# A change to a kernel

A Trainium2 kernel in Tile for eight cores. Each change is traced through the code before it is run; then its result is given, and at the end why.

## The inputs

From the reference program:

~~~python
kernel_name = 'mk_hybrid_d1_jaxref_r8_50ffb7'
~~~

The reference program's inputs, by name, type and shape, before any split over the cores:

~~~text
L0_attn_a_x: bfloat16 [16, 256, 128]
L0_attn_a_Wq: bfloat16 [128, 128]
L0_attn_a_Wk: bfloat16 [128, 128]
L0_attn_a_Wv: bfloat16 [128, 128]
L0_attn_a_Wo: bfloat16 [128, 128]
L0_attn_a_bo: bfloat16 [128]
L0_attn_a_rel_emb: bfloat16 [32, 16]
L0_attn_b_Wq: bfloat16 [128, 1024]
L0_attn_b_Wkv: bfloat16 [128, 2048]
L0_attn_b_Wout: bfloat16 [1024, 128]
L0_attn_b_bout: bfloat16 [128]
L0_ffn_gate_w: bfloat16 [16, 128]
L0_ffn_Wg: bfloat16 [16, 256, 128]
L0_ffn_Wu: bfloat16 [16, 256, 128]
L0_ffn_Wd: bfloat16 [16, 128, 256]
L0_ffn_Ws_g: bfloat16 [256, 128]
L0_ffn_Ws_u: bfloat16 [256, 128]
L0_ffn_Ws_d: bfloat16 [128, 256]
~~~

## The kernel

This version passes the check below.

~~~python
import math
from contextlib import nullcontext
import ml_dtypes
import numpy as np
import concourse.bass as bass
from concourse import mybir
from concourse.ap import AP
F32 = mybir.dt.float32
BF = mybir.dt.bfloat16
FH = mybir.dt.float16
FR = mybir.dt.float32r
U32 = mybir.dt.uint32
ACTF = mybir.ActivationFunctionType
OP = mybir.AluOpType
AX = mybir.AxisListType
PSUM = bass.MemoryType.PSUM
NEG = -1.0e30
def input_shard_spec():
    return {"L0_attn_a_x": (("core_a", "core_b", "hbm"), None, None)}
def _const_arrays():
    cols = {}
    parts = []
    pos = 0
    def put(name, a):
        nonlocal pos
        full = np.zeros((128, a.shape[1]), np.float32)
        full[: a.shape[0]] = a
        cols[name] = (pos, a.shape[1])
        parts.append(full)
        pos += a.shape[1]
    put("ident", np.eye(128, dtype=np.float32))
    put("rev", np.eye(128, dtype=np.float32)[::-1])
    split = pos
    p = np.arange(128)
    put("triu", (p[:, None] <= p[None, :]).astype(np.float32))
    e = np.arange(16)
    put("wmask", np.tile((e[None, None, :] == 4 * np.arange(4)[None, :, None] + (p // 32)[:, None, None]).reshape(128, 64), (1, 1)).astype(np.float32))
    put("slot", np.tile(np.repeat(np.arange(1, 33, dtype=np.float32), 16)[None, :], (128, 1)))
    pair = (p % 32) // 2
    inv = 1.0 / 10000.0 ** (np.arange(0, 32, 2, dtype=np.float64) / 32)
    ang = np.arange(256)[None, :] * inv[pair][:, None]
    put("cos", np.cos(ang))
    put("sin", np.sin(ang) * np.where(p % 2 == 0, -1.0, 1.0)[:, None])
    n = np.arange(384) - 127
    nn = np.maximum(n, 1).astype(np.float32)
    large = 16 + (np.log(nn / np.float32(16)).astype(np.float32) / np.float32(math.log(8.0)) * np.float32(16)).astype(np.int32)
    bucket = np.where(n < 16, np.maximum(n, 0), np.minimum(large, 31))
    oh = np.zeros((33, 384), np.float32)
    for m in range(384):
        if n[m] >= 0:
            oh[bucket[m], m] = 1.0
        else:
            oh[32, m] = NEG
    return np.concatenate(parts, axis=1).astype(ml_dtypes.bfloat16), cols, split, oh.astype(ml_dtypes.bfloat16)
def chain(*gens):
    for g in gens:
        yield from g
def drive(*streams):
    todo = [[t, n, g] for n, (t, g) in enumerate(streams)]
    while todo:
        cur = min(todo, key=lambda e: (e[0], e[1]))
        try:
            cur[0] += next(cur[2])
        except StopIteration:
            todo.remove(cur)
class Gen:
    def __init__(self, tc, ins, outs, pools):
        self.tc, self.nc, self.ins, self.outs = tc, tc.nc, ins, outs
        self.per, self.wk, self.sm, self.ps2, self.ps1, ps0 = pools
        bank = ps0.tile([128, 512], F32, name="bank")
        self.misc = [bank[:, 96 * b : 96 * b + 96] for b in range(2)]
    def mm(self, *a, **k):
        self.last_mm = self.nc.tensor.matmul(*a, **k).ins
        return self.last_mm
    def cst(self, name, rows=128):
        o, w = self.cols[name]
        return self.ct[0:rows, o : o + w]
    def setup(self):
        nc, per, ins = self.nc, self.per, self.ins
        arr, self.cols, cut, buck = _const_arrays()
        xb = per.tile([128, 4, 128], BF, name="xb")
        xs = ins["L0_attn_a_x"][:].rearrange("b (s p) d -> p b s d", p=128)
        self.ct = per.tile([128, arr.shape[1]], BF, name="ct")
        tab = nc.inline_tensor(arr, name="cst_tab")
        btab = nc.inline_tensor(buck, name="cst_bucket")
        bk = per.tile([33, 384], BF, name="bk")
        rel = per.tile([33, 16], BF, name="rel")
        nc.vector.memset(rel[:], 1.0)
        wa = per.tile([128, 4, 128], BF, name="wa")
        self.wa = wa
        nc.sync.dma_start(out=bk[:], in_=btab[:])
        nc.scalar.dma_start(out=rel[0:32, :], in_=ins["L0_attn_a_rel_emb"][:])
        nc.sync.dma_start(out=xb[:, 0:2, :], in_=xs[:, 0])
        nc.sync.dma_start(out=xb[:, 2:4, :], in_=xs[:, 1])
        nc.scalar.dma_start(out=self.ct[:, 0:cut], in_=tab[:, 0:cut])
        nc.scalar.dma_start(out=wa[:, 1, :], in_=ins["L0_attn_a_Wk"][:])
        nc.scalar.dma_start(out=wa[:, 0, :], in_=ins["L0_attn_a_Wq"][:])
        nc.scalar.dma_start(out=wa[:, 2, :], in_=ins["L0_attn_a_Wv"][:])
        self.xb = xb
        self.rot_mark = None
        self.x = [per.tile([128, 2, 128], F32, name=f"x{b}") for b in range(2)]
        self.den = per.tile([128, 136], F32, name="den")
        self.ones = per.tile([128, 128], BF, name="ones")
        nc.vector.memset(self.ones[:], 1.0)
        self.warm = per.tile([128, 512], BF, name="warm")
        nc.vector.memset(self.warm[:], 1.0)
        self.mhalf = per.tile([128, 2], F32, name="mhalf")
        nc.vector.memset(self.mhalf[:], -0.5)
        self.onesf = per.tile([16, 128], F32, name="onesf")
        nc.vector.memset(self.onesf[:], 1.0)
        self.va = []
        for b in range(2):
            v = per.tile([128, 2, 16, 18], FH, name=f"va{b}")
            nc.vector.memset(v[:], 1.0)
            self.va.append(v)
        self.vb = []
        for b in range(2):
            v = per.tile([128, 2, 16, 65], FH, name=f"vb{b}")
            nc.gpsimd.memset(v[:, :, :, 64:65], 1.0)
            self.vb.append(v)
        self.wkm = per.tile([128, 4, 128], BF, name="wkm")
        nc.vector.memset(self.wkm[:], 0.0)
        for k in range(4):
            nc.vector.tensor_copy(
                self.wkm[:, k].rearrange("p (g k e) -> p g k e", g=4, k=4)[:, :, k, :],
                wa[:, 1, :].rearrange("p (g k e) -> p g k e", g=4, k=4)[:, :, k, :],
            )
        pt = self.ps1.tile([128, 512], F32, name="pj")
        self.mm(pt[0:16, 0:384], lhsT=rel[:], rhs=bk[:], start=True, stop=True)
        tb = per.tile([16, 384], BF, name="tb")
        nc.scalar.copy(tb[:], pt[0:16, 0:384])
        junk = self.ps1.tile([128, 512], F32, name="pj")
        for _ in range(8):
            self.mm(junk[:], lhsT=self.ones[:], rhs=self.warm[:], start=True, stop=True)
        scr = nc.dram_tensor("toeplitz", [16, 384], BF)
        nc.sync.dma_start(out=scr[:], in_=tb[:])
        self.tp = per.tile([128, 16, 256], BF, name="tp")
        for k in range(4):
            nc.sync.dma_start(out=self.tp[:, k:16:4, :], in_=AP(scr, 384 * k, [[1, 128], [384 * 4, 4], [1, 256]]))
        nc.sync.dma_start(out=wa[:, 3, :], in_=ins["L0_attn_a_Wo"][:])
        bias = per.tile([128, 2, 128], BF, name="bias")
        nc.sync.dma_start(out=bias[:, 0, :], in_=ins["L0_attn_a_bo"][:].rearrange("(o d) -> o d", o=1).to_broadcast([128, 128]))
        nc.sync.dma_start(out=bias[:, 1, :], in_=ins["L0_attn_b_bout"][:].rearrange("(o d) -> o d", o=1).to_broadcast([128, 128]))
        self.bias = bias
        def transposed(name, src, rows, cols):
            t = per.tile([128, cols // 128, rows], BF, name=name)
            nc.sync.dma_start_transpose(out=t[:], in_=src)
            return t
        nc.sync.dma_start(out=self.ct[:, cut:], in_=tab[:, cut:])
        self.gwT = transposed("gwT", ins["L0_ffn_gate_w"][:], 16, 128)
        self.wsg = transposed("wsg", ins["L0_ffn_Ws_g"][:], 256, 128)
        self.wsu = transposed("wsu", ins["L0_ffn_Ws_u"][:], 256, 128)
        self.wg = transposed("wg", ins["L0_ffn_Wg"][:].rearrange("e f d -> (e f) d"), 4096, 128)
        self.wu = transposed("wu", ins["L0_ffn_Wu"][:].rearrange("e f d -> (e f) d"), 4096, 128)
        self.wsd = transposed("wsd", ins["L0_ffn_Ws_d"][:], 128, 256)
        self.wd = transposed("wd", ins["L0_ffn_Wd"][:].rearrange("e d f -> (e d) f"), 2048, 256)
        wq = per.tile([128, 1024], BF, name="wq")
        nc.sync.dma_start(out=wq[:], in_=ins["L0_attn_b_Wq"][:])
        wkv = per.tile([128, 2048], BF, name="wkv")
        nc.sync.dma_start(out=wkv[:], in_=ins["L0_attn_b_Wkv"][:])
        self.wo = per.tile([128, 8, 128], BF, name="wo")
        nc.sync.dma_start(out=self.wo[:], in_=ins["L0_attn_b_Wout"][:].rearrange("(c p) d -> p c d", p=128))
        self.wqk = (wq, wkv)
        self.wv = wkv
    def consts_a(self):
        nc, per = self.nc, self.per
        self.identf = per.tile([128, 128], F32, name="identf")
        nc.vector.tensor_copy(self.identf[:], self.cst("ident"))
    def consts_late(self):
        nc, per = self.nc, self.per
        self.woa = per.tile([128, 128], F32, name="woa")
        nc.gpsimd.tensor_copy(self.woa[:], self.wa[:, 3, :])
        self.identh = per.tile([128, 128], FH, name="identh")
        nc.gpsimd.tensor_copy(self.identh[:], self.cst("ident"))
        self.gwf = per.tile([128, 16], F32, name="gwf")
        self.mean = per.tile([128, 128], BF, name="mean")
        nc.gpsimd.memset(self.mean[:], 1.0 / 128)
    def gate_weights(self):
        nc = self.nc
        with self.tc.issue_after(self.mark):
            pt = self.ps1.tile([128, 512], F32, name="pj")
            self.mm(pt[:, 0:16], lhsT=self.mean[:], rhs=self.gwT[:, 0, :], start=True, stop=True)
        nc.vector.tensor_tensor(self.gwf[:], self.gwT[:, 0, :], pt[:, 0:16], OP.subtract)
    def rope_weights(self):
        nc, per = self.nc, self.per
        self.wrot = per.tile([128, 2, 3, 512], BF, name="wrot")
        with self.tc.issue_after(self.rs_mark):
            self.rope_copies()
    def rope_copies(self):
        nc = self.nc
        for i, w in enumerate(self.wqk):
            w4 = w[:, 0:1024].rearrange("p (h v r two) -> p h v r two", h=16, v=2, two=2)
            o = self.wrot[:, i].rearrange("p v (h r two) -> p v h r two", h=16, two=2)
            nc.gpsimd.tensor_copy(o[:, 0], w4[:, :, 0])
            nc.gpsimd.tensor_copy(o[:, 1, :, :, 0], w4[:, :, 0, :, 1])
            nc.gpsimd.tensor_copy(o[:, 1, :, :, 1], w4[:, :, 0, :, 0])
            nc.gpsimd.tensor_copy(o[:, 2], w4[:, :, 1])
    def load_x(self, b):
        self.nc.vector.tensor_copy(self.x[b][:], self.xb[:, 2 * b : 2 * b + 2, :])
    def stats(self, b, mult=1.0):
        nc, sm = self.nc, self.sm
        x = self.x[b]
        st = sm.tile([128, 2, 6], F32, name="st")
        mv = sm.tile([128, 2, 2], F32, name="mv")
        for s in range(2):
            d = nc.vector.bn_stats(out=st[:, s, :], in_=x[:, s, :])
        for s in range(2):
            d = nc.vector.bn_aggr(out=mv[:, s, :], in_=st[:, s, :])
        ve = sm.tile([128, 2], F32, name="ve")
        nc.vector.tensor_scalar(ve[:], mv[:, :, 1], scalar1=1e-5, scalar2=mult, op0=OP.add, op1=OP.mult)
        rs = sm.tile([128, 2], F32, name="rs")
        d = nc.gpsimd.tensor_tensor(rs[:], ve[:], self.mhalf[:], OP.pow)
        return mv, rs
    def norm(self, b, dtype, mult=1.0, eng=None, st=None):
        nc, wk = self.nc, self.wk
        x = self.x[b]
        mv, rs = st or self.stats(b, mult)
        xn = wk.tile([128, 2, 128], dtype, name="xn" if dtype == F32 else "xnh")
        for s in range(2):
            (eng or nc.vector).tensor_scalar(xn[:, s, :], x[:, s, :], scalar1=mv[:, s, 0:1], scalar2=rs[:, s : s + 1], op0=OP.subtract, op1=OP.mult)
        return xn
    def flip(self, xn):
        pt = self.ps1.tile([128, 512], F32, name="pj")
        for s in range(2):
            self.nc.tensor.transpose(pt[:, s * 128 : s * 128 + 128], in_=xn[:, s, :], identity=self.identf[:])
        return pt[:, 0:256]
    def transpose_to(self, dst, srcs, copy, dtype=BF):
        pt = self.ps1.tile([128, 1024], dtype, name="pj")
        n = len(srcs) * 128
        for i, s in enumerate(srcs):
            self.nc.tensor.transpose(pt[:, i * 128 : i * 128 + 128], in_=s, identity=self.identh[:] if dtype == FH else self.cst("ident"))
        copy(dst, pt[:, 0:n])
    def row_max_neg(self, mx):
        nc = self.nc
        nm = self.sm.tile([128, 2, 16], BF, name="nm")
        nc.vector.tensor_scalar(nm[:], mx[:], scalar1=-1.0, scalar2=None, op0=OP.mult)
        pt = self.ps1.tile([128, 1024], BF, name="pj")
        for qt in range(2):
            nc.tensor.transpose(pt[0:16, qt * 128 : qt * 128 + 128], in_=nm[:, qt, :], identity=self.cst("ident"))
        o = self.wk.tile([128, 256], BF, name="nmT")
        nc.vector.memset(o[:], 0.0)
        nc.vector.tensor_copy(o[0:16, :], pt[0:16, 0:256])
        return o
    def pick(self, h):
        return self.cst("ident")[:, h : h + 1].to_broadcast([128, 128])
    def check(self, flag):
        nc, sm = self.nc, self.sm
        cl = self.wk.tile([128, 136], F32, name="cl", tag="den")
        nc.vector.tensor_scalar(cl[:, 0:64], self.den[:, 0:64], scalar1=1e-25, scalar2=1e3, op0=OP.max, op1=OP.min)
        nc.vector.tensor_scalar(cl[:, 64:136], self.den[:, 64:136], scalar1=1e-25, scalar2=1e25, op0=OP.max, op1=OP.min)
        nc.vector.tensor_tensor(cl[:], cl[:], self.den[:], OP.not_equal)
        nc.vector.tensor_reduce(out=flag, in_=cl[:], axis=AX.X, op=OP.max)
    def agree(self, flags, flag):
        nc, sm = self.nc, self.sm
        bad = sm.tile([128, 1], BF, name="bad")
        nc.vector.tensor_reduce(out=bad[:], in_=flags, axis=AX.X, op=OP.max)
        pt = self.ps1.tile([128, 512], F32, name="pj")
        self.mm(pt[0:1, 0:1], lhsT=bad[:], rhs=self.ones[:, 0:1], start=True, stop=True)
        nc.vector.tensor_copy(flag, pt[0:1, 0:1])
    def bias_a(self, sc, h0, mark=None):
        nc = self.nc
        rev = self.cst("rev")
        with self.tc.issue_after(mark) if mark else nullcontext():
            for gg in range(2):
                h = h0 + 4 * gg
                self.mm(sc[:, gg, 0:256], lhsT=rev, rhs=self.tp[:, h, :], start=True, stop=False, skip_group_check=True)
                self.mm(sc[:, gg, 256:384], lhsT=rev, rhs=self.tp[:, h, 0:128], start=False, stop=False, skip_group_check=True)
    def attn_a(self, b, safe):
        nc, wk, sm = self.nc, self.wk, self.sm
        x, va = self.x[b], self.va[b]
        xT = self.flip(self.norm(b, F32, mult=8 ** 0.5))
        hi = wk.tile([128, 256], BF, name="hi")
        lo = wk.tile([128, 256], BF, name="lo")
        nc.scalar.copy(hi[:], xT)
        nc.vector.tensor_tensor(lo[:], xT, hi[:], OP.subtract)
        hl = (hi, lo)
        yield 3.5
        pq = self.ps1.tile([128, 512], F32, name="pj")
        for k in range(2):
            self.mm(pq[:, 0:256], lhsT=self.wa[:, 0, :], rhs=hl[k][:], start=k == 0, stop=k == 1)
        qT = wk.tile([128, 256], FR, name="qT")
        nc.vector.tensor_copy(qT[:], pq[:, 0:256])
        pk = self.ps2.tile([128, 4, 256], F32, name="sc")
        for t in range(4):
            for k in range(2):
                last = self.mm(pk[:, t, :], lhsT=self.wkm[:, t, :], rhs=hl[k][:], start=k == 0, stop=k == 1)
        self.mark = last
        pv = self.ps1.tile([128, 512], F32, name="pj")
        for s in range(2):
            for kk in range(2):
                self.mm(pv[:, s * 128 : s * 128 + 128], lhsT=hl[kk][:, s * 128 : s * 128 + 128], rhs=self.wa[:, 2, :], start=kk == 0, stop=kk == 1)
        pv4 = pv[:, 0:256].rearrange("p (s h e) -> p s h e", s=2, h=16)
        nc.scalar.activation(va[:, :, :, 0:8], pv4, ACTF.Copy, scale=8 ** 0.25)
        nc.vector.scalar_tensor_tensor(out=va[:, :, :, 8:16], in0=pv4, scalar=8 ** 0.25, in1=va[:, :, :, 0:8], op0=OP.mult, op1=OP.subtract)
        km = wk.tile([128, 4, 256], FR, name="km")
        for half in range(2):
            nc.scalar.copy(km[:, 2 * half : 2 * half + 2], pk[:, 2 * half : 2 * half + 2])
        yield 2.0 + (4.0 if b else 0.0)
        rev = self.cst("rev")
        nmT = None
        if safe:
            mx = sm.tile([128, 2, 16], F32, name="mx")
            for qt in range(2):
                nk = 128 * (qt + 1)
                for k in range(4):
                    for gp in range(2):
                        sc = self.ps2.tile([128, 2, 512], F32, name="sc")
                        for gg in range(2):
                            g = 2 * gp + gg
                            h = 4 * g + k
                            for kt in range(qt + 1):
                                o = (qt - kt) * 128
                                self.mm(sc[:, gg, kt * 128 : kt * 128 + 128], lhsT=self.tp[:, h, o : o + 128], rhs=rev, start=True, stop=False, skip_group_check=True)
                                self.mm(sc[:, gg, kt * 128 : kt * 128 + 128], lhsT=qT[32 * g : 32 * g + 32, qt * 128 : qt * 128 + 128], rhs=km[32 * g : 32 * g + 32, k, kt * 128 : kt * 128 + 128], start=False, stop=True, skip_group_check=True)
                        h0 = 8 * gp + k
                        nc.vector.tensor_reduce(out=mx[:, qt, h0 : h0 + 5 : 4], in_=sc[:, :, 0:nk], axis=AX.X, op=OP.max)
            nmT = self.row_max_neg(mx)
        pT = wk.tile([128, 16, 384], FH, name="pTa", tag="pT")
        av = []
        def weigh(k, gp):
            if not av:
                av.extend(self.ps1.tile([128, 512], F32, name="pj") for _ in range(2))
            for h in (8 * gp + k, 8 * gp + k + 4):
                for qt in range(2):
                    for kt in range(qt + 1):
                        o = qt * 128 if kt == 0 else 256
                        self.mm(av[qt][:, h * 18 : h * 18 + 17], lhsT=pT[:, h, o : o + 128], rhs=va[:, kt, h, 0:17], start=kt == 0, stop=kt == qt, skip_group_check=True)
        for k in range(4):
            for gp in range(2):
                sc = self.ps2.tile([128, 2, 512], F32, name="sc")
                h0 = 8 * gp + k
                if k == 0:
                    self.bias_a(sc, h0, self.mark)
                else:
                    self.bias_a(sc, h0)
                for gg in range(2):
                    h = h0 + 4 * gg
                    if safe:
                        self.mm(sc[:, gg, 0:256], lhsT=self.pick(h), rhs=nmT[:], start=False, stop=False, skip_group_check=True)
                        self.mm(sc[:, gg, 256:384], lhsT=self.pick(h), rhs=nmT[:, 128:256], start=False, stop=False, skip_group_check=True)
                for kt in range(2):
                    for gg in range(2):
                        r = 32 * (2 * gp + gg)
                        o = sc[:, gg, 0:256] if kt == 0 else sc[:, gg, 256:384]
                        last = self.mm(o, lhsT=km[r : r + 32, k, kt * 128 : kt * 128 + 128], rhs=qT[r : r + 32, kt * 128 : 256], start=False, stop=kt == 1, skip_group_check=True)
                nc.scalar.activation(pT[:, h0 : h0 + 5 : 4, :], sc[:, :, 0:384], ACTF.Exp)
                self.mark = last
                if (k, gp) != (0, 0):
                    weigh(k if gp else k - 1, 1 - gp)
                yield 0.9
        nc.gpsimd.tensor_tensor(x[:], x[:], self.bias[:, 0:1, :].to_broadcast([128, 2, 128]), OP.add)
        rl = self.den[:, b * 32 : b * 32 + 32].rearrange("p (q h o) -> p q h o", q=2, o=1)
        at = wk.tile([128, 2, 128], F32, name="at")
        weigh(3, 1)
        for qt in range(2):
            av4 = av[qt][:, 0:288].rearrange("p (h e) -> p h e", e=18)
            nc.vector.reciprocal(rl[:, qt], av4[:, :, 16:17])
            a4 = at[:, qt].rearrange("p (h e) -> p h e", e=8)
            nc.vector.tensor_reduce(out=a4, in_=av4[:, :, 0:16].rearrange("p h (k e) -> p h e k", k=2), axis=AX.X, op=OP.add)
            nc.vector.tensor_tensor(a4, a4, rl[:, qt].to_broadcast([128, 16, 8]), OP.mult)
            yield 0.9
        aTp = self.flip(at)
        aT = wk.tile([128, 256], F32, name="aT")
        nc.scalar.copy(aT[:], aTp)
        po = self.ps1.tile([128, 512], F32, name="pj")
        for s in range(2):
            self.mm(po[:, s * 128 : s * 128 + 128], lhsT=aT[:, s * 128 : s * 128 + 128], rhs=self.woa[:], start=True, stop=True)
        nc.vector.tensor_tensor(x[:].rearrange("p s d -> p (s d)"), x[:].rearrange("p s d -> p (s d)"), po[:, 0:256], OP.add)
        yield 1.5
    def attn_b(self, b, safe, after=None):
        nc, wk, sm = self.nc, self.wk, self.sm
        x = self.x[b]
        xn = self.norm(b, FH)
        xt = wk.tile([128, 256], FH, name="xt")
        self.transpose_to(xt[:], [xn[:, s, :] for s in range(2)], nc.vector.tensor_copy, FH)
        yield 3.0
        o, _ = self.cols["cos"]
        cs = self.ct[:, o : o + 512]
        tc = self.tc
        if safe and b == 0:
            self.rot_mark = None
        rot = wk.tile([128, 4, 2, 256], FH, name="rot")
        pas = wk.tile([128, 4, 2, 256], FH, name="pas")
        vb = self.vb[b]
        pT = wk.tile([128, 16, 512], BF, name="pTb", tag="pT")
        att = wk.tile([128, 2, 1024], FH, name="att")
        aT = wk.tile([128, 8, 256], FH, name="aTb", tag="att")
        rl = self.den[:, 64 + b * 32 : 96 + b * 32].rearrange("p (q h o) -> p q h o", q=2, o=1)
        def keys(t):
            sc = self.ps2.tile([128, 2, 512], F32, name="sc")
            for i in range(2):
                for v in range(2):
                    self.mm(sc[:, i, v * 256 : v * 256 + 256], lhsT=self.wrot[:, i, v, t * 128 : t * 128 + 128], rhs=xt[:], start=True, stop=True)
            pp = self.ps1.tile([128, 512], F32, name="pj")
            for i in range(2):
                self.mm(pp[:, i * 256 : i * 256 + 256], lhsT=self.wrot[:, i, 2, t * 128 : t * 128 + 128], rhs=xt[:], start=True, stop=True)
            tmp = wk.tile([128, 2, 512], FH, name="tmp")
            with tc.issue_after(self.rot_mark) if self.rot_mark else nullcontext():
                nc.vector.tensor_tensor(tmp[:], sc[:], cs.unsqueeze(1).to_broadcast([128, 2, 512]), OP.mult)
            self.rot_mark = nc.vector.tensor_tensor(rot[:, t, :, :], tmp[:, :, 0:256], tmp[:, :, 256:512], OP.add).ins
            nc.scalar.copy(pas[:, t].rearrange("p i q -> p (i q)"), pp[:])
        def scores(hp):
            sc = self.ps2.tile([128, 2, 512], F32, name="sc")
            for kt in range(2):
                for i, src in enumerate((pas, rot)):
                    for hh in range(2):
                        h = 2 * hp + hh
                        t, r = h // 4, 32 * (h % 4)
                        self.mm(sc[:, hh, kt * 256 : kt * 256 + 256], lhsT=src[r : r + 32, t, 1, kt * 128 : kt * 128 + 128], rhs=src[r : r + 32, t, 0, :], start=i == 0, stop=i == 1 and not safe, skip_group_check=True)
                if safe:
                    for hh in range(2):
                        self.mm(sc[:, hh, kt * 256 : kt * 256 + 256], lhsT=self.pick(2 * hp + hh), rhs=nmT[:], start=False, stop=True, skip_group_check=True)
            nc.scalar.activation(pT[:, 2 * hp : 2 * hp + 2, :], sc[:], ACTF.Exp, scale=0.125)
        def values(c):
            for s in range(2):
                pv = self.ps1.tile([128, 512], F32, name="pj")
                self.mm(pv[:], lhsT=xt[:, s * 128 : s * 128 + 128], rhs=self.wv[:, 1024 + c * 512 : 1536 + c * 512], start=True, stop=True)
                (nc.scalar.copy if s == 0 else nc.vector.tensor_copy)(vb[:, s, 8 * c : 8 * c + 8, 0:64], pv[:].rearrange("p (h e) -> p h e", e=64))
        cuts = (0, 6, 11, 16)
        def weigh(qt, c):
            h0, h1 = cuts[c], cuts[c + 1]
            n = h1 - h0
            av = self.ps1.tile([128, 512], F32, name="pj")
            for h in range(h0, h1):
                o = (h - h0) * 65
                for kt in range(2):
                    self.mm(av[:, o : o + 65], lhsT=pT[:, h, kt * 256 + qt * 128 : kt * 256 + qt * 128 + 128], rhs=vb[:, kt, h, :], start=kt == 0, stop=kt == 1, skip_group_check=True)
            a3 = av[:, 0 : 65 * n].rearrange("p (h e) -> p h e", e=65)
            nc.vector.reciprocal(rl[:, qt, h0:h1], a3[:, :, 64:65])
            nc.vector.tensor_tensor(att[:, qt, 64 * h0 : 64 * h1].rearrange("p (h e) -> p h e", e=64), a3[:, :, 0:64], rl[:, qt, h0:h1, :].to_broadcast([128, n, 64]), OP.mult)
        def turn(qt, c):
            self.transpose_to(aT[:, 4 * c : 4 * c + 4, qt * 128 : qt * 128 + 128], [att[:, qt, (4 * c + i) * 128 : (4 * c + i) * 128 + 128] for i in range(4)], nc.scalar.copy, FH)
        nc.gpsimd.tensor_tensor(x[:], x[:], self.bias[:, 1:2, :].to_broadcast([128, 2, 128]), OP.add)
        nmT = None
        if safe:
            for t in range(4):
                keys(t)
            mx = sm.tile([128, 2, 16], F32, name="mx")
            for qt in range(2):
                for hp in range(8):
                    sc = self.ps2.tile([128, 2, 512], F32, name="sc")
                    for hh in range(2):
                        h = 2 * hp + hh
                        t, r = h // 4, 32 * (h % 4)
                        for i, src in enumerate((rot, pas)):
                            self.mm(sc[:, hh, 0:256], lhsT=src[r : r + 32, t, 0, qt * 128 : qt * 128 + 128], rhs=src[r : r + 32, t, 1, :], start=i == 0, stop=i == 1, skip_group_check=True)
                    nc.vector.tensor_reduce(out=mx[:, qt, 2 * hp : 2 * hp + 2], in_=sc[:, :, 0:256], axis=AX.X, op=OP.max)
            nmT = self.row_max_neg(mx)
        else:
            keys(0)
            yield 1.7
        for t in range(4):
            if t < 3 and not safe:
                keys(t + 1)
                yield 0.4
            scores(2 * t)
            yield 0.9
            scores(2 * t + 1)
            if t < 2:
                values(t)
            yield 0.9
            if t > 0 and t < 3:
                weigh(0, t - 1)
                yield 0.3
                weigh(1, t - 1)
                yield 0.3
            if t == 3:
                turn(0, 0)
                turn(1, 0)
        for qt in range(2):
            weigh(qt, 2)
            yield 0.8
        if after:
            after()
        for qt in range(2):
            turn(qt, 1)
            yield 0.5
        po = self.ps1.tile([128, 2, 128], F32, name="pj")
        for s in range(2):
            for h in range(2):
                self.mm(po[64 * h : 64 * h + 64, s, :], lhsT=self.identf[:, s:128:2], rhs=x[:, h, :], start=True, stop=False, skip_group_check=True, tile_position=(0, 64 * h))
            for c in range(8):
                self.mm(po[:, s, :], lhsT=aT[:, c, s:256:2], rhs=self.wo[:, c, :], start=False, stop=c == 7, skip_group_check=True)
        nc.vector.tensor_copy(x[:], po[:])
        yield 1.5
    def ffn(self, b, n, safe, out=None, after=None):
        nc, wk, sm = self.nc, self.wk, self.sm
        x = self.x[b]
        pt = self.flip(x)
        xtf = wk.tile([128, 256], F32, name="xtf")
        nc.scalar.copy(xtf[:], pt)
        mv, rs = self.stats(b)
        pl = self.misc[b]
        for s in range(2):
            self.mm(pl[:, s * 16 : s * 16 + 16], lhsT=xtf[:, s * 128 : s * 128 + 128], rhs=self.gwf[:], start=True, stop=True)
        lg = pl[:, 0:32].rearrange("p (s e) -> p s e", s=2)
        xn = self.norm(b, FH, st=(mv, rs), eng=nc.gpsimd)
        yield 2.0
        ex = sm.tile([128, 2, 16], F32, name="ex")
        k = 128 + 4 * n + 2 * b
        su = self.den[:, k : k + 2].unsqueeze(2)
        if safe:
            mx = sm.tile([128, 2, 1], F32, name="lmx")
            nc.vector.tensor_reduce(out=mx[:, :, 0], in_=lg, axis=AX.X, op=OP.max)
            nc.vector.tensor_tensor(ex[:], lg, mx[:].to_broadcast([128, 2, 16]), OP.subtract)
            lg = ex[:]
        for s in range(2):
            nc.scalar.activation(ex[:, s], lg[:, s], ACTF.Exp, scale=rs[:, s : s + 1], accum_out=su[:, s])
        rsu = sm.tile([128, 2, 1], F32, name="rsu")
        nc.vector.reciprocal(rsu[:], su[:])
        pr = sm.tile([128, 2, 16], F32, name="pr")
        nc.vector.tensor_tensor(pr[:], ex[:], rsu[:].to_broadcast([128, 2, 16]), OP.mult)
        prh = sm.tile([128, 2, 16], FH, name="prh")
        self.rs_mark = nc.gpsimd.tensor_copy(prh[:], pr[:]).ins
        if after:
            after()
        yield 1.5
        pt = self.ps1.tile([128, 512], F32, name="pj")
        for s in range(2):
            nc.tensor.transpose(pt[0:16, s * 128 : s * 128 + 128], in_=pr[:, s, :], identity=self.identf[:])
        vals = sm.tile([16, 32], F32, name="vals")
        cur = pt[0:16, 0:256]
        for r in range(4):
            v8 = vals[:, 8 * r : 8 * r + 8]
            d = nc.vector.max(out=v8, in_=cur)
            if r < 3:
                nxt = wk.tile([16, 256], F32, name=f"tk{r}", tag="tk")
                d = nc.vector.match_replace(out=nxt[:], in_to_replace=v8, in_values=cur, imm_value=-1.0)
                cur = nxt[:]
            yield 0.9
        dg = sm.tile([16, 16], F32, name="dg")
        nc.vector.tensor_scalar(dg[:], self.identf[0:16, 0:16], scalar1=vals[:, 31:32], scalar2=None, op0=OP.mult)
        pm = self.misc[b][:, 32:48]
        self.mm(pm[:, 0:16], lhsT=self.onesf[:], rhs=dg[:], start=True, stop=True)
        ms = sm.tile([128, 2, 16], BF, name="ms")
        nc.vector.tensor_tensor(ms[:], pr[:], pm[:, 0:16].unsqueeze(1).to_broadcast([128, 2, 16]), OP.is_ge)
        pp = self.misc[b][:, 48:80]
        self.mm(pp[:, 0:16], lhsT=self.cst("triu"), rhs=ms[:, 0, :], start=True, stop=True)
        self.mm(pp[:, 16:32], lhsT=self.ones[:], rhs=ms[:, 0, :], start=True, stop=False)
        self.mm(pp[:, 16:32], lhsT=self.cst("triu"), rhs=ms[:, 1, :], start=False, stop=True)
        ps = sm.tile([128, 2, 16], BF, name="ps")
        nc.vector.tensor_tensor(ps[:], pp[:, 0:32].rearrange("p (s e) -> p s e", s=2), ms[:], OP.mult)
        xt = wk.tile([128, 256], FH, name="xt")
        self.transpose_to(xt[:], [xn[:, s, :] for s in range(2)], nc.scalar.copy, FH)
        yield 2.0
        oh = wk.tile([128, 2, 32, 16], BF, name="oh")
        sl = self.cst("slot").rearrange("p (c e) -> p c e", e=16)
        for s in range(2):
            d = nc.vector.tensor_tensor(oh[:, s], ps[:, s, :].unsqueeze(1).to_broadcast([128, 32, 16]), sl, OP.is_equal)
        pg = self.ps1.tile([128, 512], F32, name="pj")
        for s in range(2):
            self.mm(pg[:], lhsT=xn[:, s, :], rhs=oh[:, s].rearrange("p c e -> p (c e)"), start=s == 0, stop=s == 1)
        xg = wk.tile([128, 16, 32], FH, name="xg")
        nc.scalar.copy(xg[:], pg[:].rearrange("p (c e) -> p e c", e=16))
        yield 2.0
        def pair(ws, rhs_of, n_e, name):
            a = self.ps1.tile([128, 512], F32, name="pj")
            u = self.ps1.tile([128, 512], F32, name="pj")
            for o, w in ((a, ws[0]), (u, ws[1])):
                for col, lhs, rhs, wd in rhs_of(w):
                    self.mm(o[:, col : col + wd], lhsT=lhs, rhs=rhs, start=True, stop=True)
            gl = wk.tile([128, 512], FH, name="gl")
            nc.scalar.activation(gl[:], a[:], ACTF.Gelu)
            return gl, u
        hs = wk.tile([128, 512], FH, name="hs")
        gl, u = pair((self.wsg, self.wsu), lambda w: [(f * 256, w[:, 0, f * 128 : f * 128 + 128], xt[:], 256) for f in range(2)], 0, "s")
        nc.vector.tensor_tensor(hs[:], gl[:], u[:], OP.mult)
        hT = wk.tile([128, 2, 512], FH, name="hT")
        for c in range(2):
            gl, u = pair((self.wg, self.wu), lambda w: [((e % 8) * 64 + f * 32, w[:, 0, e * 256 + f * 128 : e * 256 + f * 128 + 128], xg[:, e, :], 32) for e in range(8 * c, 8 * c + 8) for f in range(2)], 8, "r")
            nc.vector.tensor_tensor(hT[:, c, :], gl[:], u[:], OP.mult)
        yield 4.5
        pw = self.ps1.tile([128, 512], F32, name="pj")
        for g in range(4):
            for s in range(2):
                for j in range(4):
                    e = 4 * g + j
                    self.mm(pw[32 * j : 32 * j + 32, g : g + 1], lhsT=oh[:, s, :, e], rhs=prh[:, s, e : e + 1], start=s == 0, stop=s == 1, skip_group_check=True, tile_position=(0, 32 * j))
        iw = sm.tile([128, 4], F32, name="iw")
        nc.vector.tensor_copy(iw[:], pw[:, 0:4])
        ohT = wk.tile([128, 2, 4, 128], BF, name="ohT")
        pt = self.ps1.tile([128, 2, 4, 128], BF, name="pj")
        for s in range(2):
            for g in range(4):
                for j in range(4):
                    nc.tensor.transpose(pt[32 * j : 32 * j + 32, s, g, :], in_=oh[:, s, :, 4 * g + j], identity=self.cst("ident"), tile_position=(0, 32 * j))
        nc.scalar.copy(ohT[:], pt[:])
        eo = wk.tile([128, 4, 128], FH, name="eo")
        for c in range(2):
            pe = self.ps1.tile([128, 2, 128], F32, name="pj")
            for gi in range(2):
                g = 2 * c + gi
                for f in range(2):
                    for j in range(4):
                        e = 4 * g + j
                        o = (e % 8) * 64 + f * 32
                        self.mm(pe[32 * j : 32 * j + 32, gi, :], lhsT=hT[:, c, o : o + 32], rhs=self.wd[:, f, e * 128 : e * 128 + 128], start=f == 0, stop=f == 1, skip_group_check=True, tile_position=(0, 32 * j))
            nc.vector.tensor_tensor(eo[:, 2 * c : 2 * c + 2, :], pe[:], iw[:, 2 * c : 2 * c + 2].unsqueeze(2).to_broadcast([128, 2, 128]), OP.mult)
        yield 2.0
        py = self.ps1.tile([128, 512], F32, name="pj")
        for s in range(2):
            o = py[:, s * 128 : s * 128 + 128]
            for f in range(2):
                self.mm(o, lhsT=hs[:, f * 256 + s * 128 : f * 256 + s * 128 + 128], rhs=self.wsd[:, f, :], start=f == 0, stop=False)
            for g in range(4):
                self.mm(o, lhsT=ohT[:, s, g, :], rhs=eo[:, g, :], start=False, stop=g == 3)
        dst = x[:].rearrange("p s d -> p (s d)") if out is None else out
        nc.vector.tensor_tensor(dst, x[:].rearrange("p s d -> p (s d)"), py[:, 0:256], OP.add)
        yield 1.5
def kernel(tc, ins, outs):
    nc = tc.nc
    with (
        tc.tile_pool(name="per", bufs=1) as per,
        tc.tile_pool(name="wk", bufs=2) as wk,
        tc.tile_pool(name="sm", bufs=4) as sm,
        tc.tile_pool(name="ps2", bufs=2, space=PSUM) as ps2,
        tc.tile_pool(name="ps1", bufs=3, space=PSUM) as ps1,
        tc.tile_pool(name="ps0", bufs=1, space=PSUM) as ps0,
    ):
        g = Gen(tc, ins, outs, (per, wk, sm, ps2, ps1, ps0))
        mine = [per.tile([128, 256 + 16 * b], BF, name=f"mine{b}") for b in range(2)]
        every = [per.tile([128, 8, 256 + 16 * b], BF, name=f"every{b}") for b in range(2)]
        nc.gpsimd.memset(mine[1][:, 256:272], 0.0)
        flag = per.tile([1, 1], mybir.dt.int32, name="flag")
        groups = [list(range(8))]
        o = outs[0][:].rearrange("(r b) (p s) d -> b p r (s d)", r=8, s=2)
        def gather(b):
            with tc.collective(replica_groups=groups, shared_outs=[every[b][:]], sems=1) as cc:
                (recv,) = cc.sems
                cc.remote_dma_broadcast_einops(every[b][:], mine[b][:], remote_sem=recv, repeat="R p f -> S p R f")
                cc.wait_inc(recv, 16, acquire=[every[b][:]])
            for k in range(2):
                (nc.sync, nc.scalar)[k].dma_start(out=o[b][:, 4 * k : 4 * k + 4], in_=every[b][:, 4 * k : 4 * k + 4, 0:256])
        def first(b):
            yield from g.attn_a(b, False)
            if b == 0:
                g.gate_weights()
            yield from g.ffn(b, 0, False)
            if b == 0:
                g.rope_weights()
        seen = []
        def ready():
            seen.append(1)
            if len(seen) == 4:
                g.check(mine[1][:, 256:257])
        marks = []
        def second(b):
            marks.append(g.rs_mark)
            yield from g.attn_b(b, False, after=ready)
            yield from g.ffn(b, 1, False, mine[b][:, 0:256], after=ready)
        with tc.manual_schedule(engines={mybir.EngineType.SP}):
            g.setup()
            g.consts_a()
            g.load_x(0)
            g.load_x(1)
            g.consts_late()
            drive((0.0, chain(first(0), second(0))), (4.0, chain(first(1), second(1))))
            tc.hold_ready_signals(groups, marks[1])
            gather(0)
            gather(1)
            g.agree(every[1][:, :, 256], flag[:])
        bad = nc.values_load(flag[:], min_val=0, max_val=128)
        with tc.If(bad != 0):
            for b in range(2):
                g.load_x(b)
                drive((0.0, g.attn_a(b, True)))
                drive((0.0, g.ffn(b, 0, True)))
                drive((0.0, g.attn_b(b, True)))
                drive((0.0, g.ffn(b, 1, True, mine[b][:, 0:256])))
                gather(b)
~~~

## The check

Each version is built for the chip and then run in the instruction-level simulator with its race detector on. The run must end, and the outputs must be finite and agree with the reference within bounds. A version can fail by a data race, a semaphore race, a deadlock, NaN or inf, wrong values, a read of memory that it has not written, or a refusal by the build. The simulator fills memory that was never written with NaN and refuses most reads of bytes that still belong to an earlier tile. Tile gives a tile its slot at its first write; tiles of one tag take their slots in the order in which the code first writes them, while other ready work may be reordered; a deadlock over slots is found when the kernel is built. The race detector takes semaphore waits and drains, with what follows from them, as order. Queue order serves between TensorE's matmuls and transposes, except in the row-tile case below; on another engine it does not order a compute instruction's write after an earlier compute instruction's read, whatever the distance. It also counts as data races, when nothing orders them, two engines on one PSUM bank and 32-partition quadrant, reads included; two matmuls from different row tiles of one tiling mode into one bank and quadrant; and two Pool instructions in which different Q7 cores both read or both write the same 16 partitions, the cores being counted from each operand's start partition. A wait on an engine's compute instruction covers its earlier compute instructions. Most reads of SBUF or PSUM bytes last written under another tensor's name are refused, padding included.

## Change 1, to the kernel above

~~~diff
--- before.py
+++ after.py
@@ -55,6 +55,9 @@
 def chain(*gens):
     for g in gens:
         yield from g
+def paced(gen, rate):
+    for d in gen:
+        yield d * rate
 def drive(*streams):
     todo = [[t, n, g] for n, (t, g) in enumerate(streams)]
     while todo:
@@ -646,7 +649,7 @@
         marks = []
         def second(b):
             marks.append(g.rs_mark)
-            yield from g.attn_b(b, False, after=ready)
+            yield from paced(g.attn_b(b, False, after=ready), 1.6)
             yield from g.ffn(b, 1, False, mine[b][:, 0:256], after=ready)
         with tc.manual_schedule(engines={mybir.EngineType.SP}):
             g.setup()
~~~

### Trace

1. Hunks.
 - Hunk 1 adds `paced(gen, rate)`, which re-yields each delay times `rate`. It touches no buffer.
 - Hunk 2 wraps `g.attn_b(b, False, after=ready)` with rate 1.6. No shape, semaphore or operand changes. What moves is the interleaving chosen by `drive`, and so perhaps the code order of first writes in the shared tags (`att`, `pT`, `xt`, `rot`, `pj`, `sc`) and of `rot_mark` and `seen`.

2. Start times. `attn_a(0)` yields 3.5 + 2.0 + 8×0.9 + 2×0.9 + 1.5 = 16.0. `ffn` yields 2.0 + 1.5 + 4×0.9 + 2.0 + 2.0 + 4.5 + 2.0 + 1.5 = 19.1. Stream 0 therefore enters `attn_b` at 35.1. Stream 1 starts at 4.0 and `attn_a(1)` costs 20.0, so it enters at 43.1. Neither number changes.

3. Offsets inside `attn_b`, unscaled: `keys(0)` 3.0, `keys(1)` 4.7, `scores(0)` 5.1, `scores(1)` 6.0. Trip t=1 begins at 6.9, and its `weigh(0, 0)` is at 9.1. Trip t=2 begins at 9.7, with `weigh(0, 1)` at 11.9. Trip t=3 begins at 12.5, `scores(7)` at 13.4, and `turn(0, 0)`, `turn(1, 0)`, `weigh(0, 2)` at 14.3. Then come `weigh(1, 2)` 15.1, `turn(0, 1)` 15.9, `turn(1, 1)` 16.4, `po` 16.9, end 18.4.

4. `ready`: does the fourth call still follow all `den` writes? Scaled, the calls fall at 60.54 (attn_b 0), 66.54 (ffn 0), 68.54 (attn_b 1) and 74.54 (ffn 1). The fourth is still the one in `ffn(1, 1)`, after `accum_out=su[:, s]` for both batches. It closes. `marks.append(g.rs_mark)` runs at 35.1 and 43.1 as before, so `marks[1]` keeps its value.

5. `rot_mark`: each `issue_after(self.rot_mark)` names a vector add emitted earlier, whichever stream emitted it. The edges point backwards in code order, so they form no cycle among themselves.

6. Tag `pT` (two slots): `pTb` of batch 0 and then of batch 1 follow two finished `pTa` tiles, and each attention holds only one. `rot`, `pas` and `xt` likewise hold one per attention. These fit in two slots.

7. Tag `att` is different: `att = wk.tile([128, 2, 1024], FH, name="att")` and `aT = wk.tile([128, 8, 256], FH, name="aTb", tag="att")` put two tiles of one attention in a tag with `bufs=2`, and both are live together. Does batch 1's `att` get its first write before batch 0's `aT`?
 - Old pace: `aT` of batch 0 at 35.1 + 14.3 = 49.4; `att` of batch 1 at 43.1 + 9.1 = 52.2. The order is att0, aT0, att1, and att0's last reader is emitted at 51.5.
 - New pace: `aT` of batch 0 at 35.1 + 1.6×14.3 = 57.98; `att` of batch 1 at 43.1 + 1.6×9.1 = 57.66.
 `drive` takes the smaller time, so stream 1's `weigh(0, 0)` is emitted first. The order becomes att0, att1, aT0.

8. Can aT0 still get a slot? att0 and att1 fill both. att1 is last read by batch 1's `turn`, whose copies write aT1, a later tile of the tag. att0 is last read by the transposes of batch 0's `turn(1, 1)`. Could those transposes run ahead, since a transpose itself writes only PSUM? Each `turn` takes a `pj` tile in `transpose_to` and releases it only after `copy(dst, pt[:, 0:n])` into aT0. `turn(0, 0)`, `turn(1, 0)` and `turn(0, 1)` each need such a tile, and `ps1` has `bufs=3`. All three copies wait for aT0's slot, so `turn(1, 1)`, the fourth, finds no `pj` slot. Its first write also comes later in code order than theirs. The `av` tiles between them cannot add a fourth slot.

9. The cycle closes: aT0 waits for att0's release, att0 for `turn(1, 1)`, that for a `pj` slot, and the slot for a copy into aT0. Reordering other ready work does not break it, because first writes in a tag keep code order. The other tag tested on this path, `pj`, only adds to the block.

10. Forecast: the new operands are none and values are untouched, so no numeric fault comes before this. The slot cycle on `att` is certain from the 57.66 against 57.98 order and is met while the kernel is built. The expected failure is a deadlock over slots.

Verdict before the run: it deadlocks (chance of passing: 4 in 100).

### Result

The version deadlocked.

~~~text
concourse.bass_interp.DeadlockException: Deadlock detected!
Tile aTb_1163 (needed by I-1507, InstTensorCopy from kernel.py::235) is waiting for a slot of tag 'att' of pool 'wk' (bufs=2); all of that tag's slots are held by att_1162, att_1272.
Tile pj_1593 (needed by I-1594, InstMatmult from kernel.py::234) is waiting for a slot of tag 'pj' (without tag= or offset=, a tile's tag is its name) of pool 'ps1' (bufs=3); all of that tag's slots are held by pj_1502, pj_1508, pj_1577.
If the tiles on a line above must be live at the same time, raise bufs= for their tag or give some of them another tag.
Core 0, ins I-1595, InstMatmult from kernel.py::234 deadlocked waiting for instruction I-1594, InstMatmult from kernel.py::234 to start in instruction I-1595
Core 0, ins I-1596, InstMatmult from kernel.py::234 deadlocked waiting for instruction I-1594, InstMatmult from kernel.py::234 to start in instruction I-1596
Core 0, ins I-1598, InstTensorCopy from kernel.py::235 deadlocked waiting for instruction I-1597, InstMatmult from kernel.py::234 to complete in instruction I-1598
Core 0, ins I-1598, InstTensorCopy from kernel.py::235 deadlocked waiting for instruction I-1594, InstMatmult from kernel.py::234 to complete in instruction I-1598
Core 0, ins I-1598, InstTensorCopy from kernel.py::235 deadlocked waiting for instruction I-1595, InstMatmult 
~~~

## Trying a fix

Steps 7 to 9 found it: `aTb_1163` waits on tag 'att', held by `att_1162` and `att_1272`, batch 1's; `pj_1593` waits behind `pj_1502`, `pj_1508` and `pj_1577`. The message is cut. Giving `aTb` its own tag removes the slot wait at the 1.6 pace.

~~~diff
--- before.py
+++ after.py
@@ -388,5 +388,5 @@
         pT = wk.tile([128, 16, 512], BF, name="pTb", tag="pT")
         att = wk.tile([128, 2, 1024], FH, name="att")
-        aT = wk.tile([128, 8, 256], FH, name="aTb", tag="att")
+        aT = wk.tile([128, 8, 256], FH, name="aTb")
         rl = self.den[:, 64 + b * 32 : 96 + b * 32].rearrange("p (q h o) -> p q h o", q=2, o=1)
         def keys(t):
~~~

Each batch then has one `att` and one `aTb`, two slots per tag, so the copies in `turn` no longer wait and `pj` drains. The new tag adds 2 x 4096 bytes per partition; the printed tiles sum to roughly 192 KiB before it and 200 KiB after, under about 208. The two `tk` chains stay 8.0 apart in start. A race in the new interleaving is the remaining risk, and a small one. Chance of passing: 90 in 100.

The patched version passed the check.

The run confirms that separating the tag ends the deadlock with the 1.6 pace intact; it does not show what the patched version does on a chip, where it was not run. The patch cures the fault: `aTb` of batch 0 no longer needs `att` of batch 0 released, and no order is added. It gives up 8192 bytes per partition for two more slots, and nothing of the change.

## Why change 1 failed

The check above states that tiles of one tag are first written in code order, so `drive` decides who gets the two slots. Before the change the entry gap of 8.0 exceeded the 5.2 between the offsets 14.3 and 9.1, so batch 0's `aTb` came first. Scaled by 1.6 the difference is 8.32. Any rate above about 1.54 reverses the order likewise (not run), which a tag of its own makes harmless here.

On a chip. The build stops while the instructions are being ordered, so no program exists and nothing reaches a chip.

The trace in hindsight. The forecast and the cycle are right, but two sentences are false. Step 9 ends by saying that `pj` only adds to the block, and step 10 calls the cycle certain from the order on `att` alone. The `pj` limit is a needed link: with a slot free, the transposes of `turn(1, 1)`, which write only PSUM, could run and release batch 0's `att` to `aTb`. Step 7 decided it, with 57.66 against 57.98. Step 8 supplied the second half, that three `pj` slots stay pinned by copies into `aTb`. The message names the holders of both tags. The gap from `pj_1577` to `pj_1593` fits four transposes and a copy, then one `scores` call, so the blocked transposes are likely `turn(1, 1)`. Steps 7 and 8 rest on printed lines and the stated order of first writes. The patched version bears this out: it keeps the order of step 7 and passes once `aTb` leaves the tag.

To carry over. When a change rescales the yields of interleaved generators, recompute the order of first writes in every tag whose live tiles, counted over all the generators, can exceed `bufs`. Then check whether the reads that would release a slot can still run, or wait in turn for something that the blocked work holds, such as a PSUM slot pinned by a blocked copy.
